# A change to a kernel

A Trainium2 kernel in raw Bass. Each change is traced through the code before it is run; then its result is given, and at the end why.

## The inputs

From the reference program:

~~~python
kernel_name = 'mk_adaln_d1_jaxref_r4_6c6e47'
_drawn_inputs = setup_inputs
def setup_inputs(seed: int=0):
    np.random.seed(seed)
    _w = jnp.asarray
    def _L0_attn_setup():
        import jax, jax.numpy as jnp
        import numpy as np
        D_MODEL = 256
        N_HEADS = 16
        HEAD_DIM = D_MODEL // N_HEADS
        NEG_INF = jnp.float32(-1e+30)
        def _alibi_causal_mask(S, dtype):
            q = jnp.arange(S)[:, None]
            k = jnp.arange(S)[None, :]
            return jnp.where(k <= q, -(q - k).astype(dtype), NEG_INF)
        key = jax.random.key(seed)
        ks = jax.random.split(key, 5)
        B, S, D = (4, 512, D_MODEL)
        scale = 1.0 / np.sqrt(D)
        x = jax.random.normal(ks[0], (B, S, D), dtype=jnp.float32)
        w_qkv = jax.random.normal(ks[1], (3 * D, D), dtype=jnp.float32) * scale
        b_qkv = jnp.zeros((3 * D,), dtype=jnp.float32)
        w_out = jax.random.normal(ks[2], (D, D), dtype=jnp.float32) * scale
        b_out = jnp.zeros((D,), dtype=jnp.float32)
        return {'x': x, 'w_qkv': w_qkv, 'b_qkv': b_qkv, 'w_out': w_out, 'b_out': b_out}
    _L0_attn_in = _L0_attn_setup()
    def _L0_ffn_setup():
        import jax, jax.numpy as jnp
        import numpy as np
        TOP_P = 0.3
        key = jax.random.key(seed)
        k1, k2, k3, k4 = jax.random.split(key, 4)
        B, S, D, H, E = (4, 1024, 256, 256, 8)
        x = jax.random.normal(k1, (B, S, D), dtype=jnp.float32)
        gate_W = jax.random.normal(k2, (E, D), dtype=jnp.float32) / np.float32(np.sqrt(D))
        expert_W = jax.random.normal(k3, (E, H, D), dtype=jnp.float32) / np.float32(np.sqrt(D))
        out_W = jax.random.normal(k4, (D, H), dtype=jnp.float32) / np.float32(np.sqrt(H))
        return {'x': x, 'gate_W': gate_W, 'expert_W': expert_W, 'out_W': out_W}
    _L0_ffn_in = _L0_ffn_setup()
    _L0_c = _w((lambda *s: np.random.randn(*s).astype(np.float32) * 0.05)(32, 256))
    _L0_wmod = _w((lambda *s: np.random.randn(*s).astype(np.float32) * 0.05)(256, 6 * 256) * 256 ** (-0.5))
    _d = {'L0_attn_x': _L0_attn_in['x'], 'L0_attn_w_qkv': _L0_attn_in['w_qkv'], 'L0_attn_b_qkv': _L0_attn_in['b_qkv'], 'L0_attn_w_out': _L0_attn_in['w_out'], 'L0_attn_b_out': _L0_attn_in['b_out'], 'L0_ffn_gate_W': _L0_ffn_in['gate_W'], 'L0_ffn_expert_W': _L0_ffn_in['expert_W'], 'L0_ffn_out_W': _L0_ffn_in['out_W'], 'L0_c': _L0_c, 'L0_wmod': _L0_wmod}
    _x0 = _d['L0_attn_x']
    _d['L0_attn_x'] = jax.random.normal(jax.random.fold_in(jax.random.key(seed), 1), (32, 512, 256), dtype=_x0.dtype)
    del _x0
    return _d
def setup_inputs(seed=0):
    import zlib
    import numpy as np
    out = dict(_drawn_inputs(seed))
    spreads = {'L0_attn_b_qkv': (0.0, 0.294), 'L0_attn_b_out': (0.0, 0.32)}
    factors = {}
    for name, (base, spread) in spreads.items():
        noise = np.random.default_rng([zlib.crc32(name.encode()), seed]).standard_normal(out[name].shape)
        drawn = base * np.exp(spread * noise) if base else spread * noise
        out[name] = jnp.asarray(drawn.astype(out[name].dtype))
    for name, factor in factors.items():
        out[name] = (out[name] * factor).astype(out[name].dtype)
    return out
~~~

## The kernel

This version passes the check below. Parts that the changes do not touch are left out, as marked.

~~~python
from contextlib import ExitStack
import numpy as np
import concourse.bass as bass
from concourse import mybir
F32 = mybir.dt.float32
F16 = mybir.dt.float16
BF16 = mybir.dt.bfloat16
ALU = mybir.AluOpType
ACT = mybir.ActivationFunctionType
AX = mybir.AxisListType
P = 128
WS = 16.0
# ... lines 13 to 17 left out
PE_AT = {
# ... lines 19 to 22 left out
    4: [(0, "qk", 0, 1), (0, "qk", 1, 1), (1, "t2", 0, -2)],
    5: [(1, "t2", 1, -2), (1, "v", 0, 1)],
    6: [(0, "mt", 2, 0), (2, "gate", 0, -2)],
    7: [(0, "pv", 0, 0), (3, "qk", 2, 1), (3, "moe", 0, -2)],
    8: [(3, "mt", 3, 0)],
    9: [(0, "qk", 3, 1), (3, "moe", 1, -2)],
    10: [],
    11: [(0, "pv", 1, 0), (3, "moe", 2, -2)],
    12: [],
    13: [(0, "moe", 3, -2)],
    14: [(0, "v", 1, 1), (0, "mt", 0, 1)],
    15: [(0, "pv", 2, 0)],
}
BANK = {("ta", 0): 1, ("ta", 1): 0, ("mt", 1): 1, ("qk", 0): 1, ("qk", 1): 0, ("t2", 0): 1, ("t2", 1): 0,
        ("mt", 2): 0, ("v", 0): 1, ("gate", 0): 0, ("qk", 2): 0, ("moe", 0): 1, ("mt", 3): 0, ("qk", 3): 1,
        ("moe", 1): 0, ("moe", 2): 0, ("moe", 3): 1, ("mt", 0): 1, ("v", 1): 0, ("out", 0): 0, ("out", 1): 0,
        ("pv", 0): 1, ("pv", 1): 1, ("pv", 2): 0, ("pv", 3): 1}
ACT_AT = {
# ... lines 41 to 43 left out
    4: [(0, "qk_hi", 0, 1), (0, "qk_hi", 1, 1), (1, "hf_c", 0, -2), (1, "hh_c", 0, -2), (2, "hf_c", 1, -2),
# ... lines 45 to 56 left out
DVE_AT = {
# ... lines 58 to 60 left out
    4: [(0, "qk_lo", 0, 1), (1, "qk_lo", 1, 1), (1, "invert", 0, -1)],
    5: [(0, "rmax", 2, 0)],
    6: [(1, "gate_max", 0, -2), (3, "gate_rest", 0, -2)],
    7: [(3, "bn_a", 0, 2), (3, "bn_a", 1, 2), (3, "rmax", 3, 0)],
    8: [(0, "qk_lo", 2, 1), (0, "zs", 0, -2)],
    10: [(0, "qk_lo", 3, 1), (1, "bn_a", 2, 2), (2, "zs", 1, -2), (2, "bn_a", 3, 2)],
    11: [(0, "ag_a", 0, 2)],
    12: [(3, "zs", 2, -2)],
    13: [(1, "zs", 3, -2), (1, "rmax", 0, 1)],
}
POOL_AT = {
# ... lines 72 to 74 left out
    1: [(0, "finish", 1, -1), (0, "x1", 0, 0), (0, "x1", 1, 0), (0, "spread", 0, 2), (0, "spread", 1, 2)],
    6: [(0, "spread", 2, 2)],
}
SP_AT = {
# ... lines 79 to 81 left out
    1: [(0, "load_stack", 2, 2), (0, "load_aug", 0, 2), (0, "store_ou", 1, 1), (0, "store_res", 0, -1),
        (0, "store_ou", 2, 1), (0, "load_gb", 0, 0), (0, "load_stack", 3, 2), (0, "load_ga", 0, 1),
        (0, "load_aug", 1, 2), (0, "store_ou", 3, 1)],
# ... lines 85 to 93 stand in the diff
ST_ROWS = 50
STACK_DMAS = 4
NEG = -1e30
def build(nc, x, w_qkv, b_qkv, w_out, b_out, gate_w, expert_w, out_w, cond, wmod,
          ident_d, mask_d, kaug_d, qaug_d, out):
    NB, S, D = x.shape
    H, HD = 16, 16
    QT = S // P
    DC = D // P
    E = gate_w.shape[0]
    HP = H // 2
    assert (S, D, QT, DC) == (512, 256, 4, 2) and E == 8
    ctx = ExitStack()
    with ctx:
        def sb(name, shape, dt):
            return ctx.enter_context(nc.sbuf_tensor(name, shape, dt))
        def sem(name):
            return ctx.enter_context(nc.semaphore(name))
        def dram(name, shape, dt):
            return nc.dram_tensor(name, shape, dt, kind="Internal").ap()
        ps = ctx.enter_context(nc.psum_tensor("ps", [P, 8, 512], F32))
        ST, MX, MISC = 0, 3, 6
# ... lines 116 to 121 left out
        moe_hi = sb("moe_hi", [P, DC, 2 * D], F16)
        moe_lo = sb("moe_lo", [P, DC, 2 * D], F16)
        gw_hi = sb("gw_hi", [P, DC, E], F16)
        gw_lo = sb("gw_lo", [P, DC, E], F16)
        bqk = sb("bqk", [P, 4], F32)
        bv = sb("bv", [P, DC], F32)
        modT = sb("modT", [P, NB, 8], F32)
# ... lines 129 to 160 left out
        x1 = sb("x1", [P, QT, D], F32)
        xn_c = sb("xn_c", [P, QT, D], F32)
# ... lines 163 to 167 left out
        hf_c = sb("hf_c", [P, DC, S], F32)
# ... lines 169 to 171 left out
        gsub = sb("gsub", [P, QT, E], F32)
        gexp = sb("gexp", [P, QT, E], F32)
        gsum = sb("gsum", [P, QT], F32)
        grec = sb("grec", [P, QT], F32)
        gp = sb("gp", [P, QT, E], F32)
        gtop = sb("gtop", [P, QT, E], F32)
# ... lines 178 to 181 left out
        zs = sb("zs", [P, QT, D], F32)
        zg = sb("zg", [P, QT, D], F32)
        res = sb("res", [P, QT, D], F32)
# ... lines 185 to 187 left out
        def lend(rows, *dims):
            size = int(np.prod(dims))
            got = spare[0:rows, taken[0]:taken[0] + size]
            taken[0] += size
            if len(dims) == 2:
                got = got.rearrange("p (a b) -> p a b", a=dims[0])
# ... lines 194 to 207 stand in the diff
        qk_d = dram("qk_d", [2, 2, P, 3, S], F16)
        ou_d = dram("ou_d", [4 * P, S], F32)
        rz_d = dram("rz_d", [H, S], F32)
        rows_d = dram("rows_d", [NB, 3 * D], F32)
        block = ctx.enter_context(nc.Block())
        s = {}
        def sm(name):
# ... lines 215 to 221 stand in the diff
                     "stack_loaded2", "stack_loaded3", "mxt_ready",
                     "v_ready", "v_evicted", "va_ready", "mx_ready", "mx_read", "mt_ready", "nm_ready",
                     "aug_loaded", "st_ready", "exp_done", "pv_done", "ou_ready", "ou_stored",
# ... lines 225 to 230 left out
        def wait(eng, name, value):
            if value > 0:
                eng.wait_ge(s[name], value)
        READ = {"ta": ("hha_ready", 2), "qk": ("qk_lo", 4), "mt": ("nm_ready", 4), "t2": ("hhc_ready", 2),
                "gate": ("gate_step", 8), "moe": ("zs_ready", 4), "v": ("v_evicted", 2), "out": ("ot_ready", 2),
                "pv": ("ou_ready", 4)}
        def live(b):
            return 0 <= b < NB
        def iterations(eng, one, first=-2):
# ... lines 240 to 250 stand in the diff
        def before(name, n, b):
            at = [k for k, x in enumerate(SIDE) if x[1:3] == (name, n)][0]
            i = b - SIDE[at][3]
# ... lines 254 to 260 stand in the diff
            return (i + 1, t - 8) if t >= 8 else (i, t + 8)
        CHUNK = [[(0, 0, 1), (1, 1, 1), (2, 2, 1), (3, 3, 1)], [(0, 1, 3), (2, 3, 1)], [(1, 2, 2)]]
        PCOL = {0: 4 * P, 1: 8 * P, 2: 7 * P}
        BLOCKS = [4, 4, 2]
        MX_AT = [(0, 5), (11, 1), (7, 1)]
# ... lines 266 to 272 left out
        def _(sp):
            def ld(name, dst, src, **kw):
                sp.dma_start(dst, src, **kw).then_inc(s[name], 16)
            ld("ld_c", c_nat, cond)
            ld("ld_c", ident[:], ident_d)
            sp.dma_start(xa[:], x[0].rearrange("(t p) d -> p t d", p=P)).then_inc(s["xa_loaded"], 16)
            wm = wmod.rearrange("(k p) n -> p k n", p=P)
            ld("ld_m", wm_nat[:, :, 0:2 * D], wm[:, :, 0:2 * D])
# ... lines 281 to 298 stand in the diff
                sp.dma_start(xa[:], x[b].rearrange("(t p) d -> p t d", p=P)).then_inc(s["xa_loaded"], 16)
            def store_qk(b, n):
                wait(sp, "qk_lo", b * 4 + n + 1)
                for g in (n // 2 * 2, n // 2 * 2 + 1):
                    wait(sp, f"stack_loaded{g}", b * STACK_DMAS * 16)
                both = 1 - n % 2
                sp.dma_start(qk_d[n % 2, n // 2, :, both:both + 2, :], qk_st[:, n % 2]).then_inc(
                    s[f"qk_stored{n}"], 16)
                sp.dma_start(qk_d[n % 2, n // 2, :, 2 * (n % 2), :], qk_st[:, n % 2, 0]).then_inc(s[f"qk_stored{n}"], 16)
            def load_stack(b, g):
                c, at = g // 2, 64 * (g % 2)
# ... lines 310 to 314 left out
                src = qk_d[:, c, at:at + 64].rearrange("k (a j r) l t -> k a j (r l) t", a=2, j=2)
                for j in range(2):
                    rows = slice(HALF * j, HALF * j + PARTS)
                    sp.dma_start(qs[rows, pr, :], src[0, :, j].rearrange("a r t -> r a t")).then_inc(done, 16)
                    sp.dma_start(kz[rows, pr, :], src[1, :, j].rearrange("a r t -> r a t")).then_inc(done, 16)
# ... lines 320 to 333 left out
            def load_o(b, _):
                wait(sp, "ou_stored", (b + 1) * 64)
                wait(sp, "om_ready", b * 2)
                src = ou_d.rearrange("(h r) t -> r h t", r=32)[0:HD]
# ... lines 338 to 342 left out
            def load_rz(b, _):
                wait(sp, "rz_stored", (b + 1) * 16)
                wait(sp, "om_ready", b * 2)
                src = rz_d.rearrange("(o h) t -> o h t", o=1).broadcast_to([HD, H, S])
                sp.dma_start(rz[:].rearrange("p c t -> p (c t)"), src).then_inc(s["rz_loaded"], 16)
            def load_c(b, _):
# ... lines 349 to 354 stand in the diff
                sp.dma_start(ga_bc[:], src).then_inc(s["ga_loaded"], 16)
            def load_gb(b, _):
                wait(sp, "zg_ready", b * 2)
                wait(sp, "rows_stored", 16)
                sp.dma_start(gb_bc[:], rows_d[b:b + 1, 2 * D:3 * D].broadcast_to([P, D])).then_inc(
                    s["gb_loaded"], 16)
            def store_res(b, _):
                wait(sp, "res_ready", (b + 1) * 2)
                sp.dma_start(out[b].rearrange("(t p) d -> p t d", p=P), res[:]).then_inc(s["res_stored"], 16)
            steps = dict(load_stack=load_stack, store_ou=store_ou, load_gb=load_gb, load_aug=load_aug, load_c=load_c,
                         store_qk=store_qk, load_a=load_a, load_z=load_z, load_o=load_o, load_ga=load_ga, store_rz=store_rz,
# ... lines 366 to 374 stand in the diff
        @block.tensor
        def _(pe):
            mm = nc.tensor.matmul
            def turn(n, src, rows=P):
                return nc.tensor.transpose(ps[:, n // 4, (n % 4) * P:(n % 4) * P + rows], src, ident[0:rows, 0:rows])
            pe.wait_ge(s["ld_c"], C_LOADS * 16)
            pe.wait_ge(s["set_dve"], SILU)
            for c in range(DC):
                x_ = turn(22 + c, c_silu[:, c * P:(c + 1) * P], NB)
            x_.then_inc(s["set_pe"], 1)
            def modulation(bank, first, parts):
                for n, part in enumerate(parts):
                    for c in range(DC):
                        for k in range(DC):
                            col = part * D + c * P
                            x_ = mm(ps[:, bank, (2 * n + c) * NB:(2 * n + c + 1) * NB], wm_nat[:, k, col:col + P],
                                    c_silu_t[:, k, :], start=(k == 0), stop=(k == DC - 1))
                x_.then_inc(s["set_pe"], 1)
            pe.wait_ge(s["ld_m"], 16)
            pe.wait_ge(s["set_dve"], SILU_T)
            modulation(5, 0, (1, 0))
            pe.wait_ge(s["ld_q"], Q_LOADS * 16)
            for n in range(12):
                x_ = turn(n, wq_nat[:, n % 6, n // 6 * P:(n // 6 + 1) * P])
                if n % 4 == 3:
                    x_.then_inc(s["set_pe"], 1)
            def modulation_b():
                pe.wait_ge(s["ld_w"], W_LOADS * 16)
# ... lines 403 to 428 stand in the diff
                    x_ = mm(dst, a, b, start=(n == 0), stop=(n == len(pairs) - 1))
                return x_
            def to(name, n, b):
# ... lines 432 to 440 stand in the diff
                for t in range(QT):
                    x_ = nc.tensor.transpose(dst[:, t * P:(t + 1) * P], xn_a[:, t, n * P:(n + 1) * P], ident[:])
                x_.then_inc(s["ta_ready"], 1)
            def t2(b, n):
                dst = to("t2", n, b)
                wait(pe, "xnc_ready", (b + 1) * QT)
                for t in range(QT):
# ... lines 448 to 453 stand in the diff
                w = slice(col, col + P)
                pairs = []
                for c in range(DC):
                    pairs += [(wqkv_hi[:, c, w], hh_a[:, c, :]), (wqkv_hi[:, c, w], hl_a[:, c, :]),
# ... lines 458 to 463 stand in the diff
                    t = slice((2 * n + u) * P, (2 * n + u + 1) * P)
                    pairs = []
# ... lines 466 to 468 left out
                    x_ = products(dst[:, u * D:(u + 1) * D], pairs)
                x_.then_inc(s["v_ready"], 1)
            def mt(b, n):
                dst = to("mt", n, b)
                wait(pe, "mxt_ready", b * 4 + n + 1)
                nc.tensor.transpose(dst[0:16, 0:P], mxt[:, n, :], ident[:]).then_inc(s["mt_ready"], 1)
            def out_(b, n):
                dst = to("out", n, b)
                wait(pe, "ol_ready", (b + 1) * 2)
                for u in range(2):
# ... lines 479 to 483 left out
                    x_ = products(dst[:, u * D:(u + 1) * D], pairs)
                x_.then_inc(s["out_ready"], 1)
            def gate(b, _):
                dst = to("gate", 0, b)
                wait(pe, "hlc_ready", (b + 1) * 2)
                for u in range(QT):
# ... lines 490 to 492 left out
                        pairs += [(hh_c[:, c, t], gw_hi[:, c, :]), (hh_c[:, c, t], gw_lo[:, c, :]),
                                  (hl_c[:, c, t], gw_hi[:, c, :])]
# ... lines 495 to 500 stand in the diff
                pairs = []
                for c in range(DC):
                    pairs += [(hh_c[:, c, t], moe_hi[:, c, :]), (hh_c[:, c, t], moe_lo[:, c, :]),
                              (hl_c[:, c, t], moe_hi[:, c, :])]
                products(dst, pairs).then_inc(s["moe_ready"], 1)
            def score(b, h, n, m):
                rows = slice(HALF * (h % 2), HALF * (h % 2) + ST_ROWS)
                half = slice(HALF * (h % 2), HALF * (h % 2) + HALF)
                bank = ps[:, ST + n, :]
                if n == 0 and m < 2:
                    x_ = mm(bank.rearrange("p (t k) -> p t k", t=QT)[:, :, HALF * m:HALF * m + HALF], mask_key(2 + m)[half],
                            EYE[half].rearrange("p (t k) -> p t k", t=QT), start=(m == 0), stop=False)
                else:
                    kt, qt, w = CHUNK[n][m - 2 if n == 0 else m]
                    col = sum(c[2] for c in CHUNK[n][:m - 2 if n == 0 else m]) * P
                    x_ = mm(bank[:, col:col + w * P], kz[rows, h // 2, kt * P:(kt + 1) * P],
                            qs[rows, h // 2, qt * P:(qt + w) * P], start=(n > 0), stop=(n > 0 or m == 5))
                if m == (MOVES[n] if n < 2 else 1) - 1:
                    x_.then_inc(s["st_ready"], 1)
            def row_score(b, pos, h, n, m):
                rows = slice(HALF * (h % 2), HALF * (h % 2) + MX_ROWS)
                half = slice(HALF * (h % 2), HALF * (h % 2) + HALF)
                bank = ps[:, MX + n, :]
                if n == 0 and m < 2:
                    x_ = mm(bank.rearrange("p (t k) -> p t k", t=QT)[:, :, HALF * m:HALF * m + HALF], mask_key(m)[half],
                            EYE[half].rearrange("p (t k) -> p t k", t=QT), start=(m == 0), stop=False)
                else:
                    qt, kt, w, col = ROWS_AT[n][m - 2 if n == 0 else m]
                    x_ = mm(bank[:, col * P:(col + w) * P], qs[rows, h // 2, qt * P:(qt + 1) * P],
                            kz[rows, h // 2, kt * P:(kt + w) * P], start=(n > 0), stop=(n > 0 or m == 5))
                if m == MOVES[n] - 1:
                    x_.then_inc(s["mx_ready"], 1)
            def both(i, t, n):
                bm, pos = max_at(i, t)
                hm = pos ^ 1
                if live(i):
# ... lines 537 to 539 left out
                if live(bm):
                    if pos % 4 == 0 and n == 0:
                        wait(pe, f"stack_loaded{pos // 4}", (bm + 1) * STACK_DMAS * 16)
                    wait(pe, "mx_read", bm * 48 + 3 * pos + n - 2)
                for m in range(MOVES[n]):
                    if live(i) and not (n == 2 and m == 1):
                        score(i, t, n, m)
                    if live(bm):
                        row_score(bm, pos, hm, n, m)
            def weigh(b, g):
                dst = to("pv", g, b)
                wait(pe, "exp_done", b * 48 + 12 * (g + 1))
                wait(pe, "va_ready", b * 4 + g + 1)
                for kt in range(QT):
                    w = (QT - 1 - kt) * P
                    for j in range(4):
                        h = 4 * g + j
                        x_ = mm(dst[32 * j:32 * j + 32, kt * P:(kt + 1) * P], va[:, kt, h, :],
                                prob[:, h % 8, kt * P:(kt + 1) * P], start=(kt == 0), stop=(kt == QT - 1))
                    if w:
                        for j in range(4):
                            h = 4 * g + j
# ... lines 562 to 585 stand in the diff
            act.wait_ge(s["ld_c"], C_LOADS * 16)
            nc.scalar.activation(c_exp, c_nat, ACT.Exp, scale=-1.0).then_inc(s["set_act"], 1)
            act.wait_ge(s["set_ready"], 2)
            act.wait_ge(s["set_dve"], MOD_A)
            def exp(b, h, n):
# ... lines 591 to 593 left out
                at, w = [(0, 512), (512, 512), (1024, 256)][n]
                nc.scalar.activation(prob[:, h % 8, at:at + w], ps[:, ST + n, 0:w], ACT.Exp,
                                     scale=1.0 / FS).then_inc(s["exp_done"], 1)
            def turned(name, ready, mod, hf, hh, hf_sem, hh_sem, hl_sem, users):
                def full(b, n):
                    wait(act, ready, b * 2 + n + 1)
                    wait(act, hl_sem, b * 2)
                    nc.scalar.activation(hf[:, n, :], ps[:, MISC + BANK[name, n], :], ACT.Identity,
                                         bias=modT[:, b, mod + 2 + n:mod + 3 + n],
                                         scale=modT[:, b, mod + n:mod + n + 1]).then_inc(s[hf_sem], 1)
                def high(b, n):
                    wait(act, ready, b * 2 + n + 1)
                    for user, per in users:
                        wait(act, user, b * per)
                    nc.scalar.activation(hh[:, n, :], ps[:, MISC + BANK[name, n], :], ACT.Identity,
                                         bias=modT[:, b, mod + 2 + n:mod + 3 + n],
# ... lines 610 to 615 stand in the diff
                    wait(act, f"qk_stored{n - 2}", (b + 1) * 32)
                else:
                    wait(act, f"qk_stored{n + 2}", b * 32)
                nc.scalar.activation(qk_st[:, k, 0, :], ps[:, MISC + BANK["qk", n], :], ACT.Identity,
                                     bias=bqk[:, 2 * k + n // 2:2 * k + n // 2 + 1]).then_inc(s["qk_hi"], 1)
            def vst_(b, n):
                wait(act, "v_ready", b * 2 + n + 1)
                wait(act, "va_ready", b * 4)
                nc.scalar.activation(vst[:, 2 * n:2 * n + 2, :],
                                     ps[:, MISC + BANK["v", n], :].rearrange("p (u d) -> p u d", u=2),
                                     ACT.Copy, scale=1.0 / WS).then_inc(s["v_evicted"], 1)
            def negm_(b, n):
                wait(act, "mt_ready", b * 4 + n + 1)
                wait(act, "aug_loaded", (b * 4 + n) * 16)
                nc.scalar.activation(negm[:], ps[0:16, MISC + BANK["mt", n], 0:P], ACT.Copy,
                                     scale=-1.0 / FS).then_inc(s["nm_ready"], 1)
            def z0_(b, n):
# ... lines 633 to 635 left out
                nc.scalar.activation(z0[:, n, :], ps[:, MISC + BANK["moe", n], 0:D], ACT.Copy,
                                     scale=scl[:, 0, n:n + 1]).then_inc(s["z0_ready"], 1)
            def sums_out(b, g):
# ... lines 639 to 641 left out
                nc.scalar.activation(ou[:, g, :], ps[:, MISC + BANK["pv", g], :], ACT.Copy).then_inc(s["ou_ready"], 1)
# ... lines 643 to 646 left out
            def o_hi(b, c):
                wait(act, "om_ready", b * 2 + c + 1)
                wait(act, "out_ready", b * 2)
                wait(act, "ol_ready", b * 2)
# ... lines 651 to 660 stand in the diff
            hf_c_, hh_c_ = turned("t2", "t2_ready", 4, hf_c, hh_c, "hfc_ready", "hhc_ready", "hlc_ready",
                                  [("moe_ready", 4), ("gate_ready", 1)])
            steps = dict(hf_a=hf_a_, hh_a=hh_a_, hf_c=hf_c_, hh_c=hh_c_, qk_hi=qk_hi, vst=vst_, negm=negm_, z0=z0_,
# ... lines 664 to 666 left out
        def _(dve):
            v = nc.vector
            k = [0]
            def step(ins):
                k[0] += 1
                ins.then_inc(s["set_dve"], 1)
                dve.wait_ge(s["set_dve"], k[0])
# ... lines 674 to 679 left out
            def aggregate(st, mv, ve, nm, names, norm, rs):
                s_st, s_ag, s_rdy = names
                def whole(b, _):
# ... lines 683 to 688 left out
                    v.tensor_scalar(ve[:], mv[:, :, 1], EPS, None, ALU.add).then_inc(s[s_rdy], 1)
                    v.tensor_scalar(nm[:], mv[:, :, 0], -1.0, None, ALU.mult).then_inc(s[s_rdy], 1)
                return whole
            def qk_lo(b, n):
                wait(dve, "qk_hi", b * 4 + n + 1)
                kk = n % 2
                v.scalar_tensor_tensor(qk_st[:, kk, 1, :], ps[:, MISC + BANK["qk", n], :],
                                       bqk[:, 2 * kk + n // 2:2 * kk + n // 2 + 1], qk_st[:, kk, 0, :], ALU.add,
                                       ALU.subtract).then_inc(s["qk_lo"], 1)
            def ot_(b, n):
# ... lines 699 to 701 left out
                v.tensor_tensor(ot[:, 2 * n:2 * n + 2, :], ps[:, MISC + BANK["out", n], :].rearrange("p (u d) -> p u d", u=2),
                                ga_bc[:, 0:1, :].broadcast_to([P, 2, D]), ALU.mult).then_inc(s["ot_ready"], 1)
            def zs_(b, n):
                wait(dve, "z0_ready", b * 4 + n + 1)
                wait(dve, "zg_ready", b * 2)
                v.scalar_tensor_tensor(zs[:, n, :], ps[:, MISC + BANK["moe", n], D:2 * D], scl[:, 1, n:n + 1], z0[:, n, :],
                                       ALU.mult, ALU.add).then_inc(s["zs_ready"], 1)
            def did(b, m):
                wait(dve, "gate_step", b * 8 + m)
            def spread8(a):
                return a[:].rearrange("p (t o) -> p t o", o=1).broadcast_to([P, QT, E])
            def gate_max(b, _):
                lg = ps[:, MISC + BANK["gate", 0], 0:QT * E].rearrange("p (t e) -> p t e", t=QT)
# ... lines 715 to 718 left out
            def gate_sum(b, _):
                wait(dve, "gate_exp", b + 1)
                v.tensor_reduce(gsum[:], gexp[:], AX.X, ALU.add).then_inc(s["gate_step"], 1)
# ... lines 722 to 728 left out
            def gate_count(b, _):
                did(b, 6)
                v.tensor_reduce(gcnt[:], gtop[:], AX.X, ALU.add).then_inc(s["gate_step"], 1)
                did(b, 7)
                v.tensor_scalar(gcnt0[:], gcnt[:], -1.0 / WS, float(E) / WS, ALU.mult, ALU.add).then_inc(s["gate_step"], 1)
# ... lines 734 to 740 left out
            def gate_rest(b, _):
# ... lines 742 to 745 left out
            def maxima(b, pos, n):
                g, h = pos // 4, pos ^ 1
                at = (h % 2) * 2 + h % 4 // 2
                wait(dve, "mx_ready", b * 48 + 3 * pos + n + 1)
                bank = ps[:, MX + n, 0:BLOCKS[n] * P]
                first, apart = MX_AT[n]
                v.tensor_reduce(mxp[:, g % 2, at, first:first + apart * (BLOCKS[n] - 1) + 1:apart],
                                bank.rearrange("p (m k) -> p m k", k=P), AX.X, ALU.max).then_inc(s["mx_read"], 1)
# ... lines 754 to 762 left out
            steps = dict(
                bn_a=stats(xa, st_a, "xa_loaded", 16, "lna_stats", "xna_ready"),
                bn_c=stats(x1, st_c, "x1_ready", 2, "lnc_stats", "xnc_ready"),
                ag_a=aggregate(st_a, mv_a, ve_a, nm_a, ("lna_stats", "lna_aggr", "lna_ready"), "xna_ready", "rsa_ready"),
                ag_c=aggregate(st_c, mv_c, ve_c, nm_c, ("lnc_stats", "lnc_aggr", "lnc_ready"), "xnc_ready", "rsc_ready"),
                qk_lo=qk_lo, ot=ot_, zs=zs_, gate_max=gate_max, gate_rest=gate_rest, gate_sum=gate_sum, gate_p=gate_p,
                gate_count=gate_count, gate_scale=gate_scale, invert=invert, rmax=rows_max)
            dve.wait_ge(s["ld_c"], C_LOADS * 16)
            dve.wait_ge(s["set_act"], 1)
            step(v.tensor_scalar(c_exp, c_exp, 1.0, None, ALU.add))
            step(v.reciprocal(c_exp, c_exp))
            step(v.tensor_tensor(c_silu, c_exp, c_nat, ALU.mult))
            assert k[0] == SILU
            dve.wait_ge(s["set_pe"], PE_SILU_T)
            flat = ps[:].rearrange("p a b -> p (a b)")
            for c in range(DC):
                step(v.tensor_copy(c_silu_t[:, c, :], flat[:, (22 + c) * P:(22 + c) * P + NB]))
            assert k[0] == SILU_T
            for t in range(QT):
                steps["bn_a"](0, t)
            steps["ag_a"](0, 0)
            def mods(bank, first):
                for n in range(2):
                    src = ps[:, bank, 2 * n * NB:2 * (n + 1) * NB].rearrange("p (c b) -> p c b", c=2)
                    at = first + 2 * n
                    step(v.tensor_scalar(modT[:, :, at:at + 2].rearrange("p b c -> p c b"), src,
                                         1.0 if n % 2 == 0 else 0.0, None, ALU.add))
            def split(hi, lo, src):
                step(v.tensor_scalar(hi, src, WS, None, ALU.mult))
                step(v.scalar_tensor_tensor(lo, src, WS, hi, ALU.mult, ALU.subtract))
            dve.wait_ge(s["set_pe"], PE_MOD_A)
            mods(5, 0)
            assert k[0] == MOD_A
            for n in range(3):
                dve.wait_ge(s["set_pe"], PE_QKV + n + 1)
                at = slice(n * 512, (n + 1) * 512)
                split(wqkv_hi[:].rearrange("p c n -> p (c n)")[:, at], wqkv_lo[:].rearrange("p c n -> p (c n)")[:, at],
                      ps[:, n, :])
            assert k[0] == WQKV
            dve.wait_ge(s["ld_q"], Q_LOADS * 16)
            step(v.tensor_scalar(bqk[:], b_raw, WS, None, ALU.mult))
            step(v.tensor_copy(mk[:], m_nat))
            assert k[0] == FIRST
            dve.wait_ge(s["set_ready"], 2)
            def mods_b():
                dve.wait_ge(s["set_pe"], PE_MOD_B)
                mods(3, 4)
                assert k[0] == MOD_B
                dve.wait_ge(s["ld_w"], W_LOADS * 16)
                for u in range(DC):
                    step(v.tensor_copy(wo_p[:, u, :].rearrange("p (c r a) -> p c r a", c=DC, r=HD),
                                       wo_nat[:, u, :].rearrange("p (a c r) -> p c r a", c=DC, r=HD)))
                assert k[0] == WO_P
            def split_weights():
                dve.wait_ge(s["set_pe"], PE_TURNED)
                split(wo_hi[:].rearrange("p c n -> p (c n)"), wo_lo[:].rearrange("p c n -> p (c n)"), ps[:, 0, :])
                step(v.tensor_copy(wo_f.rearrange("p c n -> p (c n)"), ps[:, 0, :]))
                step(v.tensor_copy(ow_t.rearrange("p c n -> p (c n)"), ps[:, 1, :]))
                for c in range(DC):
                    split(gw_hi[:, c, :], gw_lo[:, c, :], ps[:, 4, c * P:c * P + E])
# ... lines 823 to 829 stand in the diff
                step(v.tensor_scalar(g_abs, g_abs, 0.25, None, ALU.max))
                step(v.tensor_tensor(g_abs, g_abs, g_sgn, ALU.mult))
# ... lines 832 to 856 stand in the diff
            q = nc.gpsimd
            def norm(b, xt, xn, ve, nm, rs, ready, rs_sem, xn_sem, turned_sem):
# ... lines 859 to 862 left out
                for t in range(QT):
                    q.tensor_scalar(xn[:, t, :], xt[:, t, :], nm[:, t:t + 1], rs[:, t:t + 1], ALU.add,
# ... lines 865 to 872 left out
            def spread(b, g):
                wait(pool, "v_evicted", (b + 1) * 2)
                wait(pool, "pv_done", b * 4 - (3 - g))
                q.tensor_scalar(va[:, :, 4 * g:4 * g + 4, 0:HD],
                                vst[:, :, 64 * g:64 * g + 64].rearrange("p t (h d) -> p t h d", h=4),
                                1.0, 0.0, ALU.mult, ALU.add).then_inc(s["va_ready"], 1)
# ... lines 879 to 888 left out
            def add_bias(b, _):
# ... lines 890 to 892 left out
                q.tensor_tensor(xg[:], xc[:], ga_bc[:, 1:2, :].broadcast_to([P, QT, D]), ALU.add).then_inc(s["xg_ready"], 1)
            def residual(b, n):
# ... lines 895 to 899 left out
                q.tensor_tensor(x1[:, 2 * n:2 * n + 2, :], ot[:, 2 * n:2 * n + 2, :], xg[:, 2 * n:2 * n + 2, :],
                                ALU.add).then_inc(s["x1_ready"], 1)
            def finish(b, n):
# ... lines 903 to 906 left out
                q.tensor_tensor(zg[:, t, :], zs[:, t, :], gb_bc[:].rearrange("p (o d) -> p o d", o=1).broadcast_to([P, 2, D]),
# ... lines 908 to 910 left out
                q.tensor_tensor(res[:, t, :], zg[:, t, :], x1[:, t, :], ALU.add).then_inc(s["res_ready"], 1)
            def one(i):
                for t in range(SLOTS):
                    play(i, t, POOL_AT, steps)
            steps = dict(
                norm_a=lambda b, _: norm(b, xa, xn_a, ve_a, nm_a, rs_a, "lna_ready", "rsa_ready", "xna_ready", "ta_ready"),
                norm_c=lambda b, _: norm(b, x1, xn_c, ve_c, nm_c, rs_c, "lnc_ready", "rsc_ready", "xnc_ready", "t2_ready"),
# ... lines 918 to 920 left out
            q.memset(neg_half[:], -0.5).then_inc(s["set_ready"], 1)
            pool.wait_ge(s["set_ready"], 1)
            steps["norm_a"](0, 0)
            q.memset(va[:], 1.0)
            q.memset(mxp[:], -3e38).then_inc(s["set_ready"], 1)
            pool.wait_ge(s["set_ready"], 2)
# ... lines 927 to 929 left out
def constants():
    at = np.arange(P)
# ... lines 932 to 953 left out
~~~

## The check

Each version is built for the chip and then run in the instruction-level simulator with its race detector on. The run must end, and the outputs must be finite and agree with the reference within bounds. A version can fail by a data race, a semaphore race, a deadlock, NaN or inf, wrong values, a read of memory that it has not written, or a refusal by the build. The simulator fills memory that was never written with NaN and refuses most reads of bytes that still belong to an earlier tile. The race detector takes semaphore waits and drains, with what follows from them, as order. Queue order serves between TensorE's matmuls and transposes, except in the row-tile case below; on another engine it does not order a compute instruction's write after an earlier compute instruction's read, whatever the distance. It also counts as data races, when nothing orders them, two engines on one PSUM bank and 32-partition quadrant, reads included; two matmuls from different row tiles of one tiling mode into one bank and quadrant; and two Pool instructions in which different Q7 cores both read or both write the same 16 partitions, the cores being counted from each operand's start partition. A wait on an engine's compute instruction covers its earlier compute instructions. Most reads of SBUF or PSUM bytes last written under another tensor's name are refused, padding included.

## Change 1, to the kernel above

~~~diff
--- before.py
+++ after.py
@@ -85,9 +85,10 @@
     2: [(0, "load_z", 0, 1), (0, "load_o", 0, 1)],
     3: [(0, "load_c", 0, 2), (0, "store_rz", 0, 1)],
 }
-C_LOADS, Q_LOADS, W_LOADS = 2, 3, 8
+C_LOADS, Q_LOADS, W_LOADS, X_LOADS = 2, 3, 4, 7
 SILU, SILU_T, MOD_A, WQKV, FIRST, MOD_B, WO_P, WEIGHTS, GAIN, ROWS = 3, 5, 7, 13, 15, 17, 19, 28, 35, 41
-PE_SILU_T, PE_MOD_A, PE_QKV, PE_MOD_B, PE_TURNED, PE_MOE = 1, 2, 2, 6, 7, 8
+LATE = {("gate", 0): GAIN, ("moe", 0): GAIN + 2, ("moe", 1): GAIN + 4, ("moe", 2): ROWS}
+PE_SILU_T, PE_MOD_A, PE_QKV, PE_MOD_B, PE_TURNED, PE_LATE = 1, 2, 2, 6, 7, 7
 HALF = 64
 PARTS = 48
 MX_ROWS = 49
@@ -194,14 +195,23 @@
             if len(dims) == 3:
                 got = got.rearrange("p (a b c) -> p a b c", a=dims[0], b=dims[1])
             return got
+        def rows_of(buf, rows, first, *dims):
+            got = buf[:].rearrange("p a b -> p (a b)")[0:rows, first:first + int(np.prod(dims))]
+            if len(dims) == 2:
+                got = got.rearrange("p (a b) -> p a b", a=dims[0])
+            if len(dims) == 3:
+                got = got.rearrange("p (a b c) -> p a b c", a=dims[0], b=dims[1])
+            return got
         wq_nat, wo_nat, ow_nat = lend(P, 6, D), lend(P, DC, D), lend(P, DC, D)
-        ex_nat, g_nat, c_nat = lend(P, 2, DC, D), lend(E, D), lend(NB, D)
-        wm_nat, b_raw, bo_bc = lend(P, DC, 6 * D), lend(P, 4), lend(NB, D)
-        c_exp, c_silu, c_silu_t = lend(NB, D), lend(NB, D), lend(P, DC, NB)
-        g_sgn, g_abs = lend(NB, 2 * D), lend(NB, 2 * D)
-        mrow = res[:].rearrange("p a b -> p (a b)")[0:NB, 0:3 * D]
+        g_nat, c_nat, wm_nat, b_raw = lend(E, D), lend(NB, D), lend(P, DC, 5 * D), lend(P, 4)
+        c_exp, c_silu = lend(NB, D), lend(NB, D)
+        ex_nat = rows_of(zg, P, 0, 2, DC, D)
+        wg_nat = rows_of(x1, P, 0, DC, 2, D)
+        mrow = rows_of(res, NB, 0, 3 * D)
+        c_silu_t, bv_rep = rows_of(xn_c, P, 0, DC, NB), rows_of(xn_c, P, 64, DC, NB)
+        bo_bc, g_sgn = rows_of(xn_c, NB, 128, D), rows_of(xn_c, NB, 384, 2 * D)
+        g_abs = rows_of(hf_c, NB, 0, 2 * D)
         wo_p = oc[:, 0, :].rearrange("p (k d) -> p k d", k=DC)
-        bv_rep = lend(P, DC, NB)
         wo_f = zs[:, 2:4, :]
         m_nat = om[:].rearrange("p a b -> p (a b)")[:, 0:4 * P + 4 * HALF]
         ow_t = zs[:, 0:2, :]
@@ -215,7 +225,7 @@
             if name not in s:
                 s[name] = sem(name)
             return s[name]
-        for name in ("ld_c", "ld_m", "ld_q", "ld_w", "set_dve", "set_pe", "set_act", "set_ready", "rows_stored", "kaug_loaded",
+        for name in ("ld_c", "ld_m", "ld_q", "ld_w", "ld_x", "set_dve", "set_pe", "set_act", "set_ready", "rows_stored", "kaug_loaded",
                      "xa_loaded", "lna_stats", "lna_aggr", "lna_ready", "rsa_ready", "xna_ready",
                      "ta_ready", "hfa_ready", "hha_ready", "hla_ready", "qk_ready", "qk_hi", "qk_lo",
                      "qk_stored0", "qk_stored1", "qk_stored2", "qk_stored3", "stack_loaded0", "stack_loaded1",
@@ -240,11 +250,13 @@
             for i in range(first, NB + 2):
                 one(i)
         early = ("load_a", "bn_a", "ag_a", "norm_a")
-        def play(i, t, table, steps, part=None):
+        def play(i, t, table, steps, part=None, late={}):
             for place in range(4):
                 for at, name, n, off in table.get(t, []):
                     if at == place and live(i + off) and not (name in early and i + off == 0):
                         steps[name](i + off, n)
+                    elif at == place and i + off == -2 and (name, n) in late:
+                        late[name, n]()
                 if part is not None and place < 3:
                     part(i, t, place)
         SIDE = [(t, name, n, off) for t in range(SLOTS) for at, name, n, off in sorted(PE_AT.get(t, []), key=lambda x: x[0])]
@@ -254,7 +266,7 @@
             for back in range(1, 3 * len(SIDE)):
                 laps, k = divmod(at - back, len(SIDE))
                 _, other, m, off = SIDE[k]
-                if BANK[other, m] == BANK[name, n] and live(i + off + laps):
+                if BANK[other, m] == BANK[name, n] and (live(i + off + laps) or i + off + laps == -2 and (other, m) in LATE):
                     return other, m, i + off + laps
             return None
         def max_at(i, t):
@@ -281,18 +293,20 @@
             ld("ld_q", wq_nat, w_qkv.rearrange("(k p) d -> p k d", p=P))
             ld("ld_q", b_raw, b_qkv[0:2 * D].rearrange("(c p) -> p c", p=P), allow_slow_non_contiguous=True)
             ld("ld_q", m_nat, mask_d)
-            ld("ld_w", wm_nat[:, :, 2 * D:6 * D], wm[:, :, 2 * D:6 * D])
+            ld("ld_w", wm_nat[:, :, 3 * D:5 * D], wm[:, :, 3 * D:5 * D])
             ld("ld_w", wo_nat, w_out.rearrange("(k p) d -> p k d", p=P))
             ld("ld_w", ow_nat, out_w.rearrange("(k p) d -> p k d", p=P))
-            for e in range(2):
-                ld("ld_w", ex_nat[:, e], expert_w[e].rearrange("(k p) d -> p k d", p=P))
             ld("ld_w", g_nat, gate_w)
-            ld("ld_w", bo_bc, b_out.rearrange("(o d) -> o d", o=1).broadcast_to([NB, D]))
-            ld("ld_w", bv[:], b_qkv[2 * D:3 * D].rearrange("(a c r) -> r a c", c=DC, r=HD), allow_slow_non_contiguous=True)
             for j in range(2):
                 at = HALF * j + PARTS
                 sp.dma_start(kz[at:at + 2, :, :], kaug_d).then_inc(s["kaug_loaded"], 16)
                 sp.dma_start(qs[at:at + 1, :, :], qaug_d).then_inc(s["kaug_loaded"], 16)
+            for n, part in enumerate((2, 5)):
+                ld("ld_x", wg_nat[:, :, n, :], wm[:, :, part * D:(part + 1) * D])
+            for e in range(2):
+                ld("ld_x", ex_nat[:, e], expert_w[e].rearrange("(k p) d -> p k d", p=P))
+            ld("ld_x", bo_bc, b_out.rearrange("(o d) -> o d", o=1).broadcast_to([NB, D]))
+            ld("ld_x", bv[:], b_qkv[2 * D:3 * D].rearrange("(a c r) -> r a c", c=DC, r=HD), allow_slow_non_contiguous=True)
             sp.wait_ge(s["kaug_loaded"], 64)
             def load_a(b, _):
                 wait(sp, "xna_ready", b * QT)
@@ -349,6 +363,9 @@
                 wait(sp, "xg_ready", b)
                 sp.dma_start(xc[:], x[b].rearrange("(t p) d -> p t d", p=P)).then_inc(s["xc_loaded"], 16)
             def load_ga(b, _):
+                if b == 0:
+                    wait(sp, "set_dve", ROWS)
+                    sp.dma_start(rows_d, mrow).then_inc(s["rows_stored"], 16)
                 wait(sp, "ot_ready", b * 2)
                 wait(sp, "rows_stored", 16)
                 src = rows_d[b:b + 1, 0:2 * D].rearrange("o (k d) -> o k d", k=2).broadcast_to([P, 2, D])
@@ -366,9 +383,6 @@
                          load_rz=load_rz, store_res=store_res)
             def one(i):
                 for t in range(SLOTS):
-                    if (i, t) == (-1, 0):
-                        wait(sp, "set_dve", ROWS)
-                        sp.dma_start(rows_d, mrow).then_inc(s["rows_stored"], 16)
                     play(i, t, SP_AT, steps)
             iterations(sp, one)
             wait(sp, "res_stored", NB * 16)
@@ -403,26 +417,12 @@
                 modulation(3, 2, (4, 3))
             def turn_weights():
                 pe.wait_ge(s["set_dve"], WO_P)
-                for n, part in enumerate((2, 5)):
-                    for k in range(DC):
-                        mm(ps[0:NB, 2, n * D:(n + 1) * D], c_silu_t[:, k, :],
-                           wm_nat[:, k, part * D:(part + 1) * D], start=(k == 0), stop=(k == DC - 1))
                 for c in range(DC):
                     for k in range(DC):
                         turn(c * 2 + k, wo_p[:, k, c * P:(c + 1) * P])
                         turn(4 + c * 2 + k, ow_nat[:, k, c * P:(c + 1) * P])
                 for c in range(DC):
                     x_ = turn(16 + c, g_nat[:, c * P:(c + 1) * P], E)
-                x_.then_inc(s["set_pe"], 1)
-            def experts():
-                pe.wait_ge(s["set_dve"], GAIN)
-                for c in range(DC):
-                    for e in range(2):
-                        for k in range(DC):
-                            mm(ps[:, ST + c, e * D:(e + 1) * D], ex_nat[:, e, k, c * P:(c + 1) * P],
-                               ow_t[:, k, :], start=(k == 0), stop=(k == DC - 1))
-                for c in range(DC):
-                    x_ = mm(ps[0:NB, ST + 2, 0:D], bv_rep[:, c, :], wo_f[:, c, :], start=(c == 0), stop=(c == DC - 1))
                 x_.then_inc(s["set_pe"], 1)
             def products(dst, pairs):
                 for n, (a, b) in enumerate(pairs):
@@ -432,9 +432,34 @@
                 prev = before(name, n, b)
                 if prev is not None:
                     pname, pn, pb = prev
+                    if pb == -2:
+                        wait(pe, "set_dve", LATE[pname, pn])
+                        return ps[:, MISC + BANK[name, n], :]
                     rd, per = READ[pname]
                     wait(pe, rd, pb * per + (2 if pname == "gate" else pn + 1))
                 return ps[:, MISC + BANK[name, n], :]
+            def gate_rows():
+                dst = to("gate", 0, -2)
+                pe.wait_ge(s["ld_x"], X_LOADS * 16)
+                for n in range(2):
+                    for k in range(DC):
+                        x_ = mm(dst[0:NB, n * D:(n + 1) * D], c_silu_t[:, k, :], wg_nat[:, k, n, :], start=(k == 0),
+                                stop=(k == DC - 1))
+                x_.then_inc(s["set_pe"], 1)
+            def experts(c):
+                dst = to("moe", c, -2)
+                for e in range(2):
+                    for k in range(DC):
+                        x_ = mm(dst[:, e * D:(e + 1) * D], ex_nat[:, e, k, c * P:(c + 1) * P], ow_t[:, k, :],
+                                start=(k == 0), stop=(k == DC - 1))
+                x_.then_inc(s["set_pe"], 1)
+            def bias_row():
+                dst = to("moe", 2, -2)
+                for c in range(DC):
+                    x_ = mm(dst[0:NB, 0:D], bv_rep[:, c, :], wo_f[:, c, :], start=(c == 0), stop=(c == DC - 1))
+                x_.then_inc(s["set_pe"], 1)
+            late = {("gate", 0): gate_rows, ("moe", 0): lambda: experts(0), ("moe", 1): lambda: experts(1),
+                    ("moe", 2): bias_row}
             def ta(b, n):
                 dst = to("ta", n, b)
                 wait(pe, "xna_ready", (b + 1) * QT)
@@ -448,6 +473,8 @@
                     x_ = nc.tensor.transpose(dst[:, t * P:(t + 1) * P], xn_c[:, t, n * P:(n + 1) * P], ident[:])
                 x_.then_inc(s["t2_ready"], 1)
             def qk(b, n):
+                if (b, n) == (0, 0):
+                    pe.wait_ge(s["set_dve"], WQKV)
                 dst = to("qk", n, b)
                 wait(pe, "hla_ready", (b + 1) * 2)
                 col = (n % 2) * D + (n // 2) * P
@@ -458,6 +485,8 @@
                               (wqkv_lo[:, c, w], hh_a[:, c, :])]
                 products(dst, pairs).then_inc(s["qk_ready"], 1)
             def v_(b, n):
+                if (b, n) == (0, 0):
+                    pe.wait_ge(s["set_dve"], WQKV)
                 dst = to("v", n, b)
                 wait(pe, "hla_ready", (b + 1) * 2)
                 for u in range(2):
@@ -495,6 +524,8 @@
                     x_ = products(dst[:, u * E:(u + 1) * E], pairs)
                 x_.then_inc(s["gate_ready"], 1)
             def moe(b, n):
+                if (b, n) == (0, 0):
+                    pe.wait_ge(s["set_dve"], ROWS)
                 dst = to("moe", n, b)
                 wait(pe, "hlc_ready", (b + 1) * 2)
                 t = slice(n * P, (n + 1) * P)
@@ -562,24 +593,20 @@
                             mm(dst[32 * j:32 * j + 32, (kt + 1) * P:S], va[:, kt, h, :],
                                prob[:, h % 8, PCOL[kt]:PCOL[kt] + w], start=False, stop=False)
                 x_.then_inc(s["pv_done"], 1)
-            steps = dict(ta=ta, t2=t2, qk=qk, v=v_, mt=mt, out=out_, gate=gate, moe=moe, pv=weigh)
+            def qk_first(b, n):
+                if (b, n) == (0, 0):
+                    modulation_b()
+                qk(b, n)
+                if (b, n) == (0, 1):
+                    turn_weights()
+            steps = dict(ta=ta, t2=t2, qk=qk_first, v=v_, mt=mt, out=out_, gate=gate, moe=moe, pv=weigh)
             def one(i):
-                if i == 0:
-                    pe.wait_ge(s["set_dve"], ROWS)
                 for t in range(SLOTS):
-                    if (i, t) == (-1, 3):
-                        modulation_b()
-                    if (i, t) == (-1, 4):
-                        pe.wait_ge(s["set_dve"], WQKV)
-                    if (i, t) == (-1, 5):
-                        turn_weights()
                     if (i, t) == (-1, 8):
                         pe.wait_ge(s["set_dve"], WEIGHTS)
                         pe.wait_ge(s["set_ready"], 2)
                         pe.wait_ge(s["kaug_loaded"], 64)
-                    if (i, t) == (-1, 11):
-                        experts()
-                    play(i, t, PE_AT, steps, both)
+                    play(i, t, PE_AT, steps, both, late)
             iterations(pe, one)
         @block.scalar
         def _(act):
@@ -610,6 +637,8 @@
                                          scale=modT[:, b, mod + n:mod + n + 1]).then_inc(s[hh_sem], 1)
                 return full, high
             def qk_hi(b, n):
+                if (b, n) == (0, 0):
+                    act.wait_ge(s["set_dve"], FIRST)
                 wait(act, "qk_ready", b * 4 + n + 1)
                 k = n % 2
                 if n >= 2:
@@ -651,10 +680,8 @@
                 nc.scalar.activation(oh[:, c, :], om[:, c, :], ACT.Copy).then_inc(s["oh_ready"], 1)
             def one(i):
                 if i == 0:
-                    act.wait_ge(s["set_dve"], ROWS)
+                    act.wait_ge(s["set_dve"], WEIGHTS)
                 for t in range(SLOTS):
-                    if (i, t) == (-1, 4):
-                        act.wait_ge(s["set_dve"], FIRST)
                     play(i, t, ACT_AT, steps, lambda i, t, n: live(i) and exp(i, t, n))
             hf_a_, hh_a_ = turned("ta", "ta_ready", 0, hf_a, hh_a, "hfa_ready", "hha_ready", "hla_ready",
                                   [("v_ready", 2), ("qk_ready", 4)])
@@ -823,7 +850,8 @@
                 step(v.tensor_copy(bv_rep, bv[:].rearrange("p (c o) -> p c o", o=1).broadcast_to([P, DC, NB])))
                 assert k[0] == WEIGHTS
             def gains():
-                g = ps[0:NB, 2, :]
+                dve.wait_ge(s["set_pe"], PE_LATE + 1)
+                g = ps[0:NB, MISC + BANK["gate", 0], :]
                 step(v.tensor_scalar(g_sgn, g, 0.0, 2.0, ALU.is_ge, ALU.mult))
                 step(v.tensor_scalar(g_sgn, g_sgn, -1.0, None, ALU.add))
                 step(v.tensor_tensor(g_abs, g, g_sgn, ALU.mult))
@@ -832,25 +860,28 @@
                 step(v.tensor_scalar(mrow[:, 0:D], g_abs[:, 0:D], 1.0 / WS, None, ALU.mult))
                 step(v.tensor_copy(mrow[:, 2 * D:3 * D], g_abs[:, D:2 * D]))
                 assert k[0] == GAIN
-            def split_experts():
-                dve.wait_ge(s["set_pe"], PE_MOE)
-                for c in range(DC):
-                    split(moe_hi[:, c, :], moe_lo[:, c, :], ps[:, ST + c, :])
-                step(v.tensor_tensor(bo_bc, ps[0:NB, ST + 2, 0:D], bo_bc, ALU.add))
+            def split_experts(c):
+                dve.wait_ge(s["set_pe"], PE_LATE + 2 + c)
+                split(moe_hi[:, c, :], moe_lo[:, c, :], ps[:, MISC + BANK["moe", c], :])
+                assert k[0] == LATE["moe", c]
+            def gate_bias():
+                dve.wait_ge(s["set_pe"], PE_LATE + 4)
+                step(v.tensor_tensor(bo_bc, ps[0:NB, MISC + BANK["moe", 2], 0:D], bo_bc, ALU.add))
                 step(v.tensor_tensor(mrow[:, D:2 * D], g_abs[:, 0:D], bo_bc, ALU.mult))
                 assert k[0] == ROWS
+            late = {("gate_rest", 0): gains, ("zs", 0): lambda: split_experts(0), ("zs", 1): lambda: split_experts(1),
+                    ("zs", 2): gate_bias}
+            def qk_lo_first(b, n):
+                if (b, n) == (0, 0):
+                    mods_b()
+                qk_lo(b, n)
+                if (b, n) == (0, 1):
+                    split_weights()
+            steps["qk_lo"] = qk_lo_first
             def one(i):
                 for t in range(SLOTS):
-                    if (i, t) == (-1, 4):
-                        mods_b()
-                    if (i, t) == (-1, 5):
-                        split_weights()
-                    if (i, t) == (-1, 9):
-                        gains()
-                    if (i, t) == (-1, 13):
-                        split_experts()
                     bm, pos = max_at(i, t)
-                    play(i, t, DVE_AT, steps, lambda i, t, n: live(bm) and maxima(bm, pos, n))
+                    play(i, t, DVE_AT, steps, lambda i, t, n: live(bm) and maxima(bm, pos, n), late)
             iterations(dve, one)
         @block.gpsimd
         def _(pool):
~~~

### Trace

1. Hunks in order.
 - Constants: `W_LOADS` 8→4, new `X_LOADS = 7`, `LATE`, `PE_LATE = 7`.
 - Buffers: `rows_of` puts `ex_nat` in `zg`, `wg_nat` in `x1`, `mrow` in `res`. `c_silu_t`, `bv_rep`, `bo_bc` and `g_sgn` go in `xn_c`, `g_abs` in `hf_c`. `wm_nat` shrinks to 5*D.
 - Semaphores: `ld_x` added.
 - `play` and `before`: late set-up jobs at batch index -2.
 - SP: loads split over `ld_w` and `ld_x`; the `rows_d` store moves into `load_ga(0)`.
 - PE: `gate_rows`, `experts(c)`, `bias_row` in MISC banks 6 and 7; `modulation_b` and `turn_weights` around `qk(0,0)` and `qk(0,1)`; WQKV and ROWS waits move.
 - ACT: FIRST moves into `qk_hi`; ROWS becomes WEIGHTS.
 - DVE: `gains`, `split_experts(c)`, `gate_bias` as late jobs; `mods_b` and `split_weights` around `qk_lo`.

2. Sub-ranges of the host buffers. In `xn_c` (4*256 = 1024 elements): `c_silu_t` 0..63 (DC*NB = 64), `bv_rep` 64..127, `bo_bc` 128..383, `g_sgn` 384..895. They are disjoint. `wg_nat` has 2*2*256 = 1024 elements and fills `x1`; `ex_nat` has 1024 and fills `zg`. `wm_nat` is loaded at 0:2D and 3D:5D; `modulation_b` reads parts 4 and 3, so it stays below 5D. Part 2 and part 5 come from `wg_nat`. These close.

3. `ld_w` count. The remaining `ld("ld_w", ...)` calls are `wm_nat`, `wo_nat`, `ow_nat`, `g_nat`: 4 loads, 64. `W_LOADS * 16` is 64. This closes.

4. `ld_x` count. Is 7 right? `for n, part in enumerate((2, 5))` gives 2, `for e in range(2)` gives 2, `bo_bc` 1, `bv[:]` 1: six loads, 96. `gate_rows` has `pe.wait_ge(s["ld_x"], X_LOADS * 16)`, which is 112. Could another line raise `ld_x`? The name is created by this diff, and no other added line increments it; the SP set-up block is printed in full. The semaphore therefore ends at 96, and PE stops for ever at that wait. When is it met? `gate` has offset -2 in slot 6, so `i + off == -2` at i=0, slot 6.

5. Readers of the loads that moved to `ld_x`. `wg_nat` and `ex_nat` are read by PE after its `ld_x` wait. `bo_bc` is read by DVE in `gate_bias` after `set_pe` reaches `PE_LATE + 4` = 11, which follows that wait. What of `bv`? Its reader is `step(v.tensor_copy(bv_rep, bv[:]...))` at the end of `split_weights`, run by `qk_lo_first` at (0,1), i.e. i=-1, slot 4. That is far before any `ld_x` wait.

6. Is the `bv` read ordered after its DMA by another route? DVE waits before it are: `ld_c`, `ld_q`, `xa_loaded` for batch 0, `set_ready`, `ld_w` at 64 in `mods_b`, `qk_hi`, and `set_pe` at `PE_TURNED` = 7.
 - PE reaches 7 in `turn_weights` after `ld_c`, `ld_m`, `ld_q`, `ld_w` and `set_dve` waits; it has not waited on `ld_x`.
 - ACT's `qk_hi(0,0)` and `qk_hi(0,1)` wait on `set_dve` FIRST and `qk_ready`; neither covers `bv`.
 - In the set-up block SP itself waits only on `kaug_loaded` 64 after issuing `bv`, whose DMAs were issued before it.
 - `bn_a` of batch 1 starts at slot 7 of i=-1, too late to help. The Trainium skill says two DMAs of one queue are not ordered and that only the full completion increment shows the data landed.
 Before the change, `bv` was the eighth `ld_w` load and `ld_w` at 128 covered it. Now the DMA write of `bv` and the VectorE read have no order: a data race.

7. Could a line in the omitted parts supply the order? The step before the copy is the `gw_hi` split, printed directly in front of it, and no wait stands between. `ld_x` cannot occur in unchanged lines, since the name is new. This stays a fault.

8. PSUM banks in set-up. `modulation_b` writes bank 3, free until row maxima. `turn_weights` writes banks 0, 1 and 4 after `set_dve` WO_P = 19, which is above WQKV = 13, so the reads of banks 0 to 2 are over. PE waits WEIGHTS at (-1, 8) before the first row scores shown there, so banks 0, 1 and 4 are free for scores. This closes.

9. Late jobs in banks 6 and 7. `gate_rows` takes BANK 0; the previous user is `mt 2` of batch 0 in the same slot, waited through `nm_ready` 3. `experts(0)` takes BANK 1 after `v(1,0)`, waited through `v_evicted`. `experts(1)` takes BANK 0 after `mt 3`. `bias_row` takes BANK 0 after `("moe", 1)` at pb = -2, where `to` waits `LATE` = GAIN + 4 = 39. DVE order is gains (35), `split_experts(0)` (37), `split_experts(1)` (39), `gate_bias` (41); these match LATE and ROWS. `set_pe` values 8, 9, 10, 11 match `PE_LATE + 1..4`.

10. Reuse of the hosts. `x1(0)` and `xn_c(0)` are written by Pool only after `ot` of batch 0, which needs PE's `out(0)`, behind `pv(0,2)` at slot 15 of i=0 and thus behind the slot 6 to 11 jobs. `zg(0)` and `hf_c(0)` are later still. No clash there.

11. The `rows_d` store. SP waits `set_dve` ROWS inside `load_ga(0)`, in its own i=-1 list after `store_ou(0,2)`, whose source is `pv(0,2)` on PE in slot 15. DVE's ROWS at slot 12 needs nothing from SP beyond set-up loads, so this wait adds no cycle of its own.

12. Weighing. Two faults stand. The `bv` race belongs to i=-1, slot 4 on DVE, and is independent of timing, since no chain of waits links the load to the read. The `ld_x` wait of 112 against 96 hangs PE at i=0, slot 6, and is equally certain but a whole iteration later. A detector working during the run should report the unordered `bv` access first; if it were silent, the run would end in the hang. The forecast is a data race, with deadlock as the close alternative.

Verdict before the run: it fails with a data race (chance of passing: 2 in 100).

### Result

The version failed with a data race.

~~~text
RaceCondition: Single-core race (core 0)
READ(bv) without proper synchronization with prior op WRITE(bv) that updates ld_x to 96, but this READ only waited on ld_x >= 0. The prior op is SDMA packets on HWDGE queue of SP (qSPDynamicHW) engines 0,1,2,3,4,5,6,7,8,9,10,11,12,13,14,15 (#20 on engine 0).
Prior Instruction I-72 :  SP DMACopy out=[dt.float32@bv_set:[[2, 128], [1, 2], [1, 1]]] in=[dt.float32@in_L0_attn_b_qkv_set+512:[[1, 16], [16, 16], [1, 1]]] queue=qSPDynamicHW mode=Copy oob_is_err=True cce_op=AluOpType.bypass single_packet=False ant_dge_precooked=False  update:S[ld_x]+=16
Current Instruction I-32309 : DVE TensorCopy wait:S[set_dve]>=27 out=[dt.float32@xn_c_set+64:[[1024, 128], [1, 64]]] in=[dt.float32@bv_set:[[2, 128], [1, 2], [0, 32]]]  update:S[set_dve]++1
~~~

## Trying a fix

Steps 4 to 6 found both faults. The message's READ(bv) is the `bv_rep` copy in `split_weights`; `ld_x` at 96 marks the sixth and last load, unwaited. `bv` must return to `ld_w`, which `mods_b` awaits; the remaining five `ld_x` loads need `X_LOADS` 5, not 7.

~~~diff
--- before.py
+++ after.py
@@ -86,5 +86,5 @@
     3: [(0, "load_c", 0, 2), (0, "store_rz", 0, 1)],
 }
-C_LOADS, Q_LOADS, W_LOADS, X_LOADS = 2, 3, 4, 7
+C_LOADS, Q_LOADS, W_LOADS, X_LOADS = 2, 3, 5, 5
 SILU, SILU_T, MOD_A, WQKV, FIRST, MOD_B, WO_P, WEIGHTS, GAIN, ROWS = 3, 5, 7, 13, 15, 17, 19, 28, 35, 41
 LATE = {("gate", 0): GAIN, ("moe", 0): GAIN + 2, ("moe", 1): GAIN + 4, ("moe", 2): ROWS}
@@ -298,4 +298,5 @@
             ld("ld_w", ow_nat, out_w.rearrange("(k p) d -> p k d", p=P))
             ld("ld_w", g_nat, gate_w)
+            ld("ld_w", bv[:], b_qkv[2 * D:3 * D].rearrange("(a c r) -> r a c", c=DC, r=HD), allow_slow_non_contiguous=True)
             for j in range(2):
                 at = HALF * j + PARTS
@@ -307,5 +308,4 @@
                 ld("ld_x", ex_nat[:, e], expert_w[e].rearrange("(k p) d -> p k d", p=P))
             ld("ld_x", bo_bc, b_out.rearrange("(o d) -> o d", o=1).broadcast_to([NB, D]))
-            ld("ld_x", bv[:], b_qkv[2 * D:3 * D].rearrange("(a c r) -> r a c", c=DC, r=HD), allow_slow_non_contiguous=True)
             sp.wait_ge(s["kaug_loaded"], 64)
             def load_a(b, _):
~~~

VectorE waits for `ld_w` at 80, all five loads, before it reads `bv`. TensorE waits for `ld_x` at 80, again all five loads, so the hang at `gate_rows` goes too. The `set_dve` and `set_pe` counts stay in step, and the borrowed parts of `x1`, `xn_c`, `zg`, `res` and `hf_c` are finished with before batch 0 writes them. The remaining risk lies in left-out waits and in the late jobs, which have not run yet. Chance of passing: 85 in 100.

The patched version passed the check.

The pass confirms both parts of the repair together: the `bv` read is ordered and `gate_rows` no longer hangs. Neither was tested alone, and the patched version was not run on a chip. It cures the fault and gives up only the deferral of the `bv` load, for which `modulation_b` now also waits. The forecast that `x1` and `xn_c` are free in time leans on the left-out place of `out`; the run bears it out.

## Why change 1 failed

The rule is the Trainium skill's, on its DMA page: only the full completion increment shows that a load has landed, so a reader is safe once it is ordered after a wait for the full count of the semaphore that its load raises; the wait may be its own or that of another engine which it follows through semaphores. Before the change the `W_LOADS` wait in `mods_b` gave that order to the copy in `split_weights`.

On a chip nothing orders the read either, so stale bytes are possible. They are unlikely so late in the stream (not run). The wait for 112 would hang a chip.

The trace in hindsight. Steps 5 and 6 decided it, and the message names their pair. Step 6's list of VectorE waits leaves out `set_act`, `lna_stats`, `lna_aggr`, the lower counts of `set_pe` and the `set_dve` wait in `step`. Step 7 is false in "no wait stands between": `step` waits for `set_dve` after each instruction, and the message shows that wait at 27. None of these waits covers the load of `bv`.

Step 9 is false in "`experts(0)` takes BANK 1 after `v(1,0)`". In slot 7, `pv` 0 of batch 0 stands at place 0 and has `BANK` 1, so `to` waits `ou_ready` for 1.

Step 11 is false in "needs nothing from SP beyond set-up loads". Before slot 12 of i=0, DVE runs `bn_a` for batch 1, which needs `load_a`, and maxima that depend on `stack_loaded`. The patched version, which keeps the `ROWS` wait in `load_ga`, shows that no cycle results.

Step 10 rests on the place of `out` in `PE_AT`, which is left out.

Step 4's second fault, six loads against 112, is real by the code, but no run reached it.

To carry over. When loads are moved to a new semaphore, find every reader of each moved buffer and check that a wait on that semaphore precedes it, and recount the loads against the constant waited for.
